# A change to a kernel

A Trainium2 kernel in raw Bass for eight cores. Each change is traced through the code before it is run; then its result is given, and at the end why.

## The inputs

From the reference program:

~~~python
kernel_name = 'mk_seq_postln_d2_jaxref_1024_09e852'
~~~

The reference program's inputs, by name, type and shape, before any split over the cores:

~~~text
L0_attn_x: float32 [8, 2048, 1024]
L0_attn_wq: float32 [1024, 256]
L0_attn_bq: float32 [256]
L0_attn_wqc: float32 [256, 896]
L0_attn_bqc: float32 [896]
L0_attn_wqr: float32 [1024, 128]
L0_attn_bqr: float32 [128]
L0_attn_wkv: float32 [1024, 256]
L0_attn_bkv: float32 [256]
L0_attn_wkr: float32 [1024, 128]
L0_attn_bkr: float32 [128]
L0_attn_wkc: float32 [256, 896]
L0_attn_bkc: float32 [896]
L0_attn_wv: float32 [256, 1024]
L0_attn_bv: float32 [1024]
L0_attn_wo: float32 [1024, 1024]
L0_attn_bo: float32 [1024]
L0_ffn_Wg: float32 [1024, 32]
L0_ffn_W1: float32 [32, 1024, 512]
L0_ffn_W2: float32 [32, 512, 1024]
L0_ffn_W3: float32 [32, 1024, 512]
L0_ffn_Ws1: float32 [1024, 1024]
L0_ffn_Ws2: float32 [1024, 1024]
L0_ffn_Ws3: float32 [1024, 1024]
L1_attn_wq: float32 [64, 1024]
L1_attn_wk: float32 [64, 1024]
L1_attn_wv: float32 [64, 1024]
L1_attn_wo: float32 [1024, 64]
L1_ffn_w_gate: int32 [3072, 1024]
L1_ffn_w_up: int32 [3072, 1024]
L1_ffn_w_down: int32 [1024, 3072]
~~~

## The kernel

This version passes the check below. Parts that the changes do not touch are left out, as marked.

~~~python
import math
import numpy as np
import ml_dtypes
import concourse.bass as bass
import concourse.mybir as mybir
from concourse.bass import IndirectOffsetOnAxis
from concourse.bass_utils import run_bass_kernel_spmd
F32 = mybir.dt.float32
BF16 = mybir.dt.bfloat16
I32 = mybir.dt.int32
U32 = mybir.dt.uint32
U8 = mybir.dt.uint8
# ... lines 13 to 15 left out
S = 2048
# ... lines 17 to 27 left out
for _c, _dd in UNITS:
    FIRST.append(FIRST[-1] + 4 * (_c + 1))
NSTEP = FIRST[-1]
STEP = []
for _u, (_c, _dd) in enumerate(UNITS):
    for _kb in range(4 * (_c + 1)):
        STEP.append((_u, _c, _dd, _kb))
MASKED = [0]
for _u, _c, _dd, _kb in STEP:
    MASKED.append(MASKED[-1] + (_kb >= 4 * _c))
# ... lines 38 to 40 left out
for _p in range(NSTEP // 2):
    SUMMED.append(SUMMED[-1] + (_p not in PAIR_LAST))
# ... lines 43 to 46 left out
AFTER = {q: p for p, q in enumerate(BEFORE) if q is not None}
# ... lines 48 to 51 left out
HSLOT = {u: i % 2 for i, u in enumerate(SWI)}
BANK = {"b0": 0, "b1": 1, "b2": 2, "b3": 3, "b4": 4, "b5": 5, "f6": 6, "f7": 7,
# ... lines 54 to 61 left out
def loads(p):
    if source(p)[0] in ("sh", "direct"):
        return [("wd", p, i) for i in range(6)]
    return [("wl", p)]
# ... lines 66 to 73 left out
def outproj_items(tt):
    out = []
    for hf in range(2):
        out += [([("op", tt, hf, i)], i == 3) for i in range(4)]
        out[-1][0].append(("oe", tt, hf))
# ... lines 79 to 84 left out
def norm_one(c):
    ta, tb, tc, td = [4 * c + i for i in range(4)]
    op = {tt: outproj_items(tt) for tt in (ta, tb, tc, td)}
    rt = {tt: router_items(tt) for tt in (ta, tb, tc, td)}
    for i in range(3):
        op[tc][i][0].append(("L1", ta, i))
        rt[ta][2 * i][0].append(("L1", tc, i))
    op[tc][5][0].append(("L2", ta))
    op[tc][6][0].append(("L3", ta))
    op[td][2][0].append(("L2", tb))
    op[td][4][0].append(("L3", tb))
    for late, tt in ((tb, tc), (tc, td)):
        rt[late][4][0].append(("L2", tt))
        rt[late][5][0].append(("L3", tt))
    if c:
        op[tb][0][0].insert(0, ("R2", c - 1))
        op[tb][4][0].insert(0, ("R3", c - 1))
        op[tb][6][0].append(("pl", 8 * c - 8))
        op[tb][7][0].append(("pl", 8 * c - 7))
        op[tb] = op[tb][:4] + [([("RX", c - 1), ("pf", c - 1)], True), ([], True)] + op[tb][4:] + slot_table(c - 1)
    out = op[ta] + op[tb] + op[tc] + op[td] + rt[ta] + rt[tb] + rt[tc] + rt[td]
    if c == 2:
        out += [([("R2", c)], True), ([], True), ([], True), ([("RX", c), ("pf", c)], True), ([], True)]
        out += [([("R3", c)], True), ([], True), ([("pl", 8 * c), ("pl", 8 * c + 1)], True)] + slot_table(c)
    return out
def slot_table(c):
    out = [([("hot", 8 * c + i)] + ([("pl", 8 * c + i + 2)] if i < 6 else []), False) for i in range(7)]
    return out + [([("hot", 8 * c + 7), ("tb", c)], True)]
def attention_steps(seq):
# ... lines 114 to 134 stand in the diff
    for c in range(NCH):
        e = FIRST[8 * c + 8]
        put(e + 2, ("SE", c), ("EV", 8 * c + 7))
        if c < 3:
            for i in range(4):
                put(e + 3 + (i if c else i // 2), ("RQ", c, i))
            put(e + (7 if c else 5), ("HL", c))
    queue, held, spread = [], False, []
    for g in range(NSTEP + 3):
        if g < NSTEP:
            seq.append(("S", g))
        if g >= 4 and g % 2 == 0:
            seq += [("X", g - 4), ("X", g - 3), ("SM", (g - 4) // 2)]
        seq += fixed.get(g, [])
        for c in range(3):
            if g == FIRST[8 * c + 8] + (10 if c else 8):
                spread = [("BC", c, dd) for dd in range(8)]
        if spread and not held:
            it = spread.pop(0)
            seq += [it, ("NO",) + it[1:]]
            if not spread:
                queue += norm_one(it[1])
        elif g % 2 or spread:
            for items, closed in queue[:2]:
                seq += items
                held = not closed
# ... lines 161 to 163 left out
def tail_steps(seq):
    def flat(slots):
        return [it for items, closed in slots for it in items]
    def gu(c, m):
        return [("gu", SH0, c, m)]
    def up(c, m):
        return [("up", SH0, c, m)]
    def dn(c, m):
        return [("dn", SH0, c, 2 * m), ("dn", SH0, c, 2 * m + 1)]
    def rows(tt):
        return [("tp", tt, 0, 0), ("tp", tt, 0, 1), ("te", tt, 0), ("tp", tt, 1, 0), ("tp", tt, 1, 1), ("te", tt, 1),
                ("xt", tt)]
    def logits(tt):
        return [("rt", tt, 0), ("rt", tt, 1), ("rl", tt)]
    def fold(tt):
        return [("rm", tt), ("re", tt)]
    seq += [("lt", c) for c in range(3)]
    seq += [("RQ", 3, i) for i in range(4)] + [("HL", 3)] + gu(0, 0) + gu(0, 1)
    for dd in range(8):
        seq += [("BC", 3, dd), ("NO", 3, dd)]
        if dd % 2:
            seq += [("ly3", 12 + dd // 2)]
        if dd == 4:
            seq += up(0, 0)
    seq += up(0, 1) + gu(0, 2) + [("cast", 14)] + loads(1)
# ... lines 189 to 195 stand in the diff
    seq += [("R2", 3)] + gu(2, 0) + [("RX", 3), ("pf", 3)] + up(2, 0) + gu(2, 1) + [("R3", 3)]
    seq += [("pl", 24), ("pl", 25)] + up(2, 1) + gu(2, 2)
    for j in range(24, 32):
        seq += [("hot", j)] + ([("pl", j + 2)] if j < 30 else [])
        if j == 25:
            seq += up(2, 2) + gu(2, 3)
        if j == 27:
            seq += up(2, 3) + dn(1, 1)
        if j == 29:
            seq += dn(1, 2) + dn(1, 3)
# ... lines 206 to 212 stand in the diff
def expert_steps(seq):
    late = loads(AFTER[0])
    for e in range(EXP):
        for m in range(4):
            seq.append(("eg", e, m))
            if e and m < 3:
                seq += [("ed", e - 1, 2 * m), ("ed", e - 1, 2 * m + 1), ("sc", 3 * (e - 1) + m)]
            if e + 1 < EXP and m < 3:
                b = 3 * (e + 1) + m
                seq.append(("tr", b))
                if b + NXG < NBLK:
                    seq.append(("gt", b + NXG))
            if e and m == 2:
                late += loads(AFTER[e]) if e in AFTER and AFTER[e] < FF0 else []
                if e == 27:
                    seq += [("lx2", c) for c in range(3)]
            take = 1 + m % 2
            seq += late[:take]
            late = late[take:]
    return late
def combine_steps(seq, late):
    for c in range(NCH):
        for m in range(4):
            seq.append(("gu", SH1, c, m))
            if c == 0:
# ... lines 238 to 241 left out
            else:
# ... lines 243 to 245 left out
                if (c, m) == (1, 1):
                    seq += late + loads(AFTER[31])
                if (c, m) == (2, 0):
                    seq += loads(AFTER[32])
    for tt in range(12, 16):
        combine_tile(seq, tt)
    seq += loads(AFTER[SH1])
    seq += [("Q", 0), ("M2b", 15), ("t2", 14), ("kv", 13), ("kv", 14), ("t2", 15), ("Q", 1), ("My", 15),
            ("kv", 15), ("en",), ("Q", 2), ("LM", 0), ("LM", 1), ("Q", 3)]
def combine_tile(seq, tt):
    for hf in range(2):
        seq.append(("dc", tt, hf))
    if tt + NYR < 16:
        seq.append(("yl", tt + NYR))
    seq.append(("M2a", tt))
    if tt >= 1:
        seq.append(("M2b", tt - 1))
    if tt >= 2:
        seq.append(("t2", tt - 2))
    if tt >= 3:
        seq.append(("kv", tt - 3))
def last_steps(seq):
# ... lines 268 to 271 left out
    for tt in range(4):
# ... lines 273 to 276 left out
    for i, (p, c) in enumerate(FFN_UNITS):
        for m in range(4):
            seq.append(("gu", p, c, m))
            tt = 4 * c + 4 + m
            if p == FF0 and c < 3:
                if m >= 2:
                    seq.append(("t3", tt - 2))
                seq += out(tt)
                if m:
                    seq.append(("N2b", tt - 1))
            if p == FF0 + 1 and c < 3:
                seq += [[("N2b", 4 * c + 7), ("t3", 4 * c + 6)], [("t3", 4 * c + 7)], [], []][m]
            if i:
                q, b = FFN_UNITS[i - 1]
                seq += [("dn", q, b, 2 * m), ("dn", q, b, 2 * m + 1)]
                if q == NPASS - 1:
                    seq.append(("Za", 4 * b + m))
                    if 4 * b + m:
                        seq.append(("Zb", 4 * b + m - 1))
                if m == 3 and b == 3 and q in AFTER:
                    seq += loads(AFTER[q])
    for t in range(4):
        seq += [("dn", NPASS - 1, 3, 2 * t), ("dn", NPASS - 1, 3, 2 * t + 1), ("Za", 12 + t), ("Zb", 11 + t)]
    seq.append(("Zb", 15))
def build_sequence():
    seq = []
    for c in range(NCH):
        seq += [("A", c, m) for m in (4, 5)] + [("RP", c, nm) for nm in "qk"] \
            + [("A", c, m) for m in range(4)] + [("G7", c)] + ([("B", c - 2)] if c >= 2 else [])
        if c + 2 < NCH:
# ... lines 307 to 321 stand in the diff
    combine_steps(seq, late)
    last_steps(seq)
    return seq
SEQ = build_sequence()
class SelfSem:
    def __init__(self, eng, handle):
        self.eng = eng
        self.handle = handle
        self.n = 0
    def mark(self, instr):
        self.n += 1
        return instr.then_inc(self.handle, 1)
    def wait(self):
        self.eng.wait_ge(self.handle, self.n)
class Kern:
    def __init__(self):
        nc = bass.Bass("TRN2", target_bir_lowering=False, dynamic_dma_scratch_size=8192)
        self.nc = nc
        self.sems = {}
        self.filled = {}
        self.taken = {}
        self.done = {}
        d = {}
        def din(name, shape, dt=F32):
            d[name] = nc.dram_tensor(name, shape, dt, kind="ExternalInput").ap()
        def dmid(name, shape, dt):
# ... lines 348 to 370 left out
        def sb(name, shape, dt):
            return nc.alloc_sbuf_tensor(name, shape, dt).ap()
        self.psum = nc.alloc_psum_tensor("psum", [128, 4096], F32).ap()
        self.bA = sb("bA_s", [128, 6], F32)
        self.bqc = sb("bqc_s", [128, 7], F32)
        self.bkc = sb("bkc_s", [128, 7], F32)
        self.tri = sb("tri_s", [128, 128], BF16)
        self.upper = sb("upper_s", [128, 128], BF16)
        self.identb = sb("identb_s", [128, 128], BF16)
        self.identf = sb("identf_s", [128, 128], F32)
        self.normsel = sb("normsel_s", [128, 64], BF16)
        self.sumsel = sb("sumsel_s", [128, 60], BF16)
        self.pairsel = sb("pairsel_s", [128, 64], BF16)
        self.diagsel = sb("diagsel_s", [128, 8], F32)
        self.iota = sb("iota_s", [128, 128], F32)
        self.number = sb("number_s", [128, 64], F32)
        self.wg = sb("wg_s", [128, 256], F32)
        self.foldsel = sb("foldsel_s", [128, 32], F32)
        self.negmb = sb("negmb", [128, 32], F32)
        self.nr = sb("nr", [128, 8], F32)
        self.diag = sb("diag", [128, 8], F32)
        self.mhalf = sb("mhalf", [128, 1], F32)
        self.st = sb("st", [128, 4 * 24], F32)
        self.lgc = sb("lgc", [128, 128], F32)
        self.m8 = sb("m8", [128, 32], F32)
        self.ix8 = sb("ix8", [128, 32], U32)
        self.ixf = sb("ixf", [128, 16], F32)
        self.t4 = sb("t4", [128, 16], F32)
        self.se = sb("se", [128, 4], F32)
        self.pos = sb("pos", [128, 16], F32)
        self.jj = sb("jj", [128, 16], F32)
        self.lane = sb("lane", [128, 16], F32)
        self.blk = sb("blk", [128, 16], F32)
# ... lines 404 to 410 stand in the diff
        return self.scr[:, off:off + elems * size].bitcast(dt)
    def memory(self):
        f = lambda off, n: self.at(off, n, F32)
        h = lambda off, n: self.at(off, n, BF16)
        self.y = f(0, 16 * 1024).rearrange("p (t d) -> p t d", t=16)
        self.wA = h(0, 6 * 1024).rearrange("p (m k n) -> p m k n", m=6, k=8)
        self.wc = {"k": h(12288, 1792).rearrange("p (k n) -> p k n", k=2),
# ... lines 418 to 425 stand in the diff
        self.k = h(98304, 32 * 512).rearrange("p (c d n) -> p c d n", c=4, d=8)
        self.v = h(131072, 128 * 128).rearrange("p (t d n) -> p t d n", t=16, d=8)
        self.wo = h(163840, 8192).rearrange("p (k n) -> p k n", k=8)
        self.sq = h(163840, 16 * 512).rearrange("p (i n) -> p i n", i=16)
        self.cos = [f(180224 + 4096 * i, 512) for i in range(2)]
        self.sin = [f(182272 + 4096 * i, 512) for i in range(2)]
        self.rot = {"q": f(188416, 512), "k": f(190464, 512)}
        self.rope = {"q": f(192512, 512), "k": f(194560, 512)}
        self.E = [h(180224 + 2048 * i, 1024).rearrange("p (i n) -> p i n", i=2) for i in range(NE)]
        self.xb = [h(o, 1024) for o in (190464, 206848)]
        self.hot = [f(190464 + 1024 * i, 256).rearrange("p (s n) -> p s n", s=2) for i in range(2)]
        self.val = [f(192512 + 1536 * i, 384).rearrange("p (s w b) -> p s w b", s=2, w=2) for i in range(2)]
        self.xtf = [f(o, 1024).rearrange("p (k n) -> p k n", k=8) for o in (192512, 90112)]
        self.sub = f(192512, 128)
        self.oh = h(193024, 512)
        self.tmp = f(194048, 512)
        self.xtb = [h(o, 1024).rearrange("p (k n) -> p k n", k=8) for o in (196608, 208896)]
        self.bo_f = f(196608, 1024)[64:65, :]
        self.biassel = h(203776, 128)[64:128, :]
        self.lgt = f(198656, 128)
        self.mtot = f(199168, 32)
        self.bo2 = h(200704, 1024)[64:128, :]
        self.ones = f(202752, 128)
        self.rec = f(203776, 512)[0:64, :]
        self.hl = h(205824, 512)
        self.xT = h(98304, 16 * 1024).rearrange("p (t k n) -> p t k n", t=16, k=8)
# ... lines 452 to 469 left out
        self.kv = h(94208, 2048).rearrange("p (t n) -> p t n", t=16)
# ... lines 471 to 476 left out
    def bank(self, slot, n=1):
        b = BANK[slot]
        return self.psum[:, b * 512:(b + n) * 512]
    def take(self, slot, key):
        n = self.taken.get(slot, 0)
        self.taken[slot] = n + 1
        self.filled[key] = (slot, n + 1)
        return n, self["free_" + slot], self["full_" + slot]
    def use(self, key):
        slot, n = self.filled[key]
        return self["full_" + slot], n, self["free_" + slot], slot
    def stats(self, tt):
        return self.st[:, (tt % 4) * 24:(tt % 4) * 24 + 24]
def pass_end(p):
    if SH0 < p < SH1:
        return ("ed", p - 1, 5)
    return ("dc", 15, 1) if p == SH1 else ("dn", p, 3, 7)
def fslot(i):
    return "f6" if i % 2 == 0 else "f7"
def xtf(K, tt):
    return K.xtf[tt % 2 if tt >= 12 else 0]
def filler(tt, i):
    return "f7" if tt < 12 else fslot(i)
def wait_pass(K, eng, p):
    if BEFORE[p] is not None:
        full, n, free, slot = K.use(pass_end(BEFORE[p]))
        eng.wait_ge(full, n)
    elif p == 1:
        eng.wait_ge(K["ctx"], NSTEP)
    elif p == 2:
        eng.wait_ge(K["ctx"], NSTEP)
        full, n, free, slot = K.use(("op", 15, 1))
        eng.wait_ge(full, n)
    elif p == 3:
# ... lines 511 to 522 stand in the diff
    for k in range(8):
        if order == 0 and k % 4 == 0:
            t.wait_ge(K["xt%d_%d" % (c % 2, k // 4)], 16 * (c // 2 + 1))
        mm = t.matmul(K.bank(slot), K.wA[:, m, k, :], x[:, k, :], start=(k == 0), stop=(k == 7))
    mm.then_inc(full, 1)
def pe_value(K, t, c, j):
    tt, hf = j // 2, j % 2
    if c == 0 and j == 0:
        t.wait_ge(K["wv"], 16)
# ... lines 532 to 543 stand in the diff
    nm, m = ("k", i) if i < 7 else ("q", i - 7)
    if c == 0 and i == 0:
# ... lines 546 to 559 stand in the diff
    mm.then_inc(full, 1)
def pe_norms(K, t, c, w, h):
    slot = "f7" if c == 3 else fslot(w)
    if h == 0:
        n, free, full = K.take(slot, ("N", c, w))
        if c == 0 and w == 0:
            t.wait_ge(K["const"], 16 * 14)
        if n:
            t.wait_ge(free, n)
    t.wait_ge(K["sq" + "qk"[w]], 8 * c + 4 * h + 4)
    for j in range(4):
        mm = t.matmul(K.bank(slot)[32 * j:32 * j + 32, :], K.normsel[:, 32 * h:32 * h + 32],
                      K.sq[:, 8 * w + 4 * h + j, :], start=(h == 0), stop=(h == 1))
    if h == 1:
        mm.then_inc(K["full_" + slot], 1)
def pe_bound(K, t, c):
    n, free, full = K.take("f7", ("B", c))
    t.wait_ge(free, n)
    t.wait_ge(K["diag"], c + 1)
# ... lines 579 to 587 stand in the diff
    j = max(kb - 4 * c, 0)
    ps = K.psum[:, (g % 2) * 1024:(g % 2 + 1) * 1024].rearrange("p (i n) -> p i n", i=2)
    for i in range(2):
        po = 64 * i
        mm = t.matmul(ps[:, i, 128 * j:512],
                      K.k[po:po + 64, kb // 4, dd, (kb % 4) * 128:(kb % 4 + 1) * 128],
                      K.q[po:po + 64, c, dd, 128 * j:512], start=True, stop=True)
    mm.then_inc(K["score"], 1)
def pe_context(K, t, g):
    u, c, dd, kb = STEP[g]
    nkb = 4 * (c + 1)
    if kb >= 4 * c:
# ... lines 600 to 607 stand in the diff
        mm = t.matmul(ps[64 * i:64 * i + 64, 128 * j:512], K.v[:, kb, dd, 64 * i:64 * i + 64],
                      K.E[g % NE][:, i, 128 * j:512], start=(kb == 0), stop=(kb == nkb - 1))
    mm.then_inc(K["ctx"], 1)
def pe_sums(K, t, pair):
    u, c, dd, kb = STEP[2 * pair]
    if dd == 0 and kb == 0:
        n, free, full = K.take("f6", ("SM", c))
        t.wait_ge(free, n)
    sel = K.sumsel[:, 28 - 4 * dd:60 - 4 * dd]
    for odd in (1, 0):
        j = max(kb + odd - 4 * c, 0)
        for i in range(2):
            row = 64 * odd + 32 * i
            mm = t.matmul(K.bank("f6")[row:row + 32, 128 * j:512], sel,
                          K.E[(2 * pair + odd) % NE][:, i, 128 * j:512],
                          start=(dd == 0 and kb == 0), stop=(dd == 7 and kb + 2 == 4 * (c + 1)))
    mm.then_inc(K["full_f6" if pair in PAIR_LAST else "summed"], 1)
def pe_broadcast(K, t, c, dd):
    slot = "f7" if c < 3 else fslot(dd)
    n, free, full = K.take(slot, ("BC", c, dd))
    t.wait_ge(free, n)
    t.wait_ge(K["hl"], c + 1)
    for i in range(2):
        r = 32 * i + 4 * dd
        mm = t.matmul(K.bank(slot)[64 * i:64 * i + 64, :], K.pairsel[:, r:r + 1].broadcast_to([128, 64]),
                      K.hl, start=True, stop=True)
# ... lines 634 to 642 left out
    slot = filler(tt, hf)
    if i == 0:
        n, free, full = K.take(slot, ("op", tt, hf))
# ... lines 646 to 650 left out
        mm = t.matmul(K.bank(slot), K.q[:, c, k, r * 128:(r + 1) * 128],
                      K.wo[:, k, hf * 512:(hf + 1) * 512], start=False, stop=(k == 7))
# ... lines 653 to 655 left out
    slot = filler(tt, hf)
    if i == 0:
        n, free, full = K.take(slot, ("tp", tt, hf))
# ... lines 659 to 663 left out
        mm = t.transpose(K.bank(slot)[:, j * 128:(j + 1) * 128], K.y[:, tt, k * 128:(k + 1) * 128],
                         K.identf)
    if i == 1:
        mm.then_inc(K["full_" + slot], 1)
def pe_router(K, t, tt, i):
    slot = filler(tt, tt)
    if i == 0:
        n, free, full = K.take(slot, ("rt", tt))
        t.wait_ge(free, n)
        for hf in range(2):
            f, m, evacuated, s = K.use(("tp", tt, hf))
            t.wait_ge(evacuated, m)
    for j in range(4):
        k = 4 * i + j
        mm = t.matmul(K.bank(slot)[32 * j:32 * j + 32, 0:128], K.wg[:, k * 32:(k + 1) * 32], xtf(K, tt)[:, k, :],
                      start=(i == 0), stop=(i == 1))
# ... lines 680 to 683 left out
    slot = filler(4 * c, 1)
    if i == 0:
        n, free, full = K.take(slot, ("tb", c))
# ... lines 687 to 689 left out
        mm = t.matmul(K.bank(slot)[:, 0:192], K.hot[j % 2][:, q, :], K.val[j % 2][:, q, :, :],
                      start=(i == 0 and q == 0), stop=(i == 7 and q == 1))
    mm.then_inc(K["full_" + slot if i == 7 else "placed"], 1)
def pe_router_fold(K, t, tt):
    slot = filler(tt, tt + 1)
    n, free, full = K.take(slot, ("rm", tt))
    t.wait_ge(free, n)
    f, m, evacuated, s = K.use(("rt", tt))
    t.wait_ge(evacuated, m)
    t.matmul(K.bank(slot)[:, 0:32], K.lgt, K.foldsel, start=True, stop=True).then_inc(full, 1)
def pe_prefix(K, t, c):
    slot = filler(4 * c, 0)
    n, free, full = K.take(slot, ("pf", c))
    t.wait_ge(free, n)
    t.wait_ge(K["M"], c + 1)
    ones = K.sumsel[:, 28:29].broadcast_to([128, 128])
    for r in range(4):
        o = K.bank(slot)[:, r * 32:(r + 1) * 32]
        mm = t.matmul(o, K.upper, K.M[:, r * 32:(r + 1) * 32], start=True, stop=False)
        for s in range(r):
            mm = t.matmul(o, ones, K.M[:, s * 32:(s + 1) * 32], start=False, stop=False)
        mm = t.matmul(o, ones, K.mrun, start=False, stop=True)
    mm.then_inc(full, 1)
def act_proj(K, a, c, m):
    full, n, free, slot = K.use(("A", c, m))
# ... lines 715 to 721 stand in the diff
    full, n, free, slot = K.use(("C", c, i))
    a.wait_ge(full, n)
    dst = K.k[:, c, m, :] if nm == "k" else K.q[:, c, m, :]
    b = K.bkc if nm == "k" else K.bqc
    a.activation(dst, K.bank(slot), AF.Gelu, bias=b[:, m:m + 1]).then_inc(free, 1)
def act_rope_gelu(K, a, c):
    a.wait_ge(K["roped"], 2 * c + 2)
    a.activation(K.q[:, c, 7, :], K.rope["q"], AF.Gelu).then_inc(K["g7"], 1)
    a.activation(K.k[:, c, 7, :], K.rope["k"], AF.Gelu).then_inc(K["g7"], 1)
def act_exp(K, a, g):
    u, c, dd, kb = STEP[g]
    a.wait_ge(K["score"], g + 1)
    if dd == 0 and kb == 0:
        full, n, copied, slot = K.use(("B", c))
        a.wait_ge(copied, n)
    if g >= NE:
        pair = (g - NE) // 2
        if pair in PAIR_LAST:
            full, n, copied, slot = K.use(("SM", PAIR_LAST[pair]))
            a.wait_ge(full, n)
        else:
            a.wait_ge(K["summed"], SUMMED[pair + 1])
    j = max(kb - 4 * c, 0)
    ps = K.psum[:, (g % 2) * 1024:(g % 2 + 1) * 1024].rearrange("p (i n) -> p i n", i=2)
    a.activation(K.E[g % NE][:, :, 128 * j:512], ps[:, :, 128 * j:512], AF.Exp,
# ... lines 747 to 766 left out
def dve_rope(K, v, c, nm):
    m = 4 if nm == "q" else 5
    full, n, free, slot = K.use(("A", c, m))
    if c == 0 and nm == "q":
        v.wait_ge(K["bias"], 16 * 4)
    if nm == "q":
# ... lines 773 to 776 left out
    ps, sin, r, x = K.bank(slot), K.sin[c % 2], K.rot[nm], K.rope[nm]
# ... lines 778 to 782 left out
def dve_value(K, v, c, j):
    tt, hf = 4 * c + j // 2, j % 2
    full, n, free, slot = K.use(("V", c, j))
# ... lines 786 to 789 left out
def dve_square(K, v, c, dd):
    if dd < 7:
        full, n, free, slot = K.use(("C", c, dd))
# ... lines 793 to 795 left out
    if c and dd == 0:
        full, n, free, slot = K.use(("N", c - 1, 1))
# ... lines 798 to 800 left out
def dve_norm_max(K, v, own, c, w):
    full, n, free, slot = K.use(("N", c, w))
# ... lines 803 to 812 left out
    full, n, free, slot = K.use(("B", c))
    v.wait_ge(full, n)
    v.tensor_copy(K.negmb[:, c * 8:(c + 1) * 8], K.bank(slot)[:, 0:8]).then_inc(free, 1)
def dve_mask(K, v, g):
    u, c, dd, kb = STEP[g]
    j = kb - 4 * c
# ... lines 819 to 822 left out
def dve_evac(K, v, u):
# ... lines 824 to 826 left out
        full, n, normed, slot = K.use(("BC", c - 1, dd))
        v.wait_ge(normed, n)
    v.tensor_copy(K.cx[:, dd, :], K.bank("d%d" % (4 + u % 2))).then_inc(K["cxe"], 1)
def dve_sums(K, v, c):
    full, n, free, slot = K.use(("SM", c))
# ... lines 832 to 842 left out
    full, n, free, slot = K.use(("SM", c))
# ... lines 844 to 849 left out
        full, n, free, slot = K.use(("BC", c - 1, 7))
# ... lines 851 to 854 left out
def dve_norm(K, v, c, dd):
    full, n, free, slot = K.use(("BC", c, dd))
    v.wait_ge(full, n)
    v.wait_ge(K["cxe"], 8 * c + dd + 1)
# ... lines 859 to 866 left out
def dve_outproj(K, v, tt, hf):
    full, n, free, slot = K.use(("op", tt, hf))
    if hf == 0:
        v.wait_ge(K["ly%d" % (tt // 4) if tt < 12 else "ly3_%d" % (tt - 12)], 16)
# ... lines 871 to 908 left out
    full, n, free, slot = K.use(("tp", tt, hf))
# ... lines 910 to 921 left out
        full, n, free, slot = K.use(("tp", tt, hf))
# ... lines 923 to 928 left out
        full, n, copied, slot = K.use(("tb", 2))
# ... lines 930 to 934 left out
    full, n, free, slot = K.use(("tp", tt, 1))
# ... lines 936 to 942 left out
        full, n, free, slot = K.use(("tp", tt, hf))
# ... lines 944 to 946 left out
    full, n, free, slot = K.use(("rt", tt))
# ... lines 948 to 953 left out
    full, n, free, slot = K.use(("pf", c))
# ... lines 955 to 979 left out
    v.scalar_tensor_tensor(K.lane, K.jj, -128.0, K.pos, ALU.mult, ALU.add).then_inc(K["slot"], 1)
# ... lines 981 to 999 left out
    full, n, free, slot = K.use(("tb", c))
# ... lines 1001 to 1005 left out
    prior, m, added, s = K.use(("tb", c - 1))
# ... lines 1007 to 1020 left out
    full, n, free, slot = K.use(("rm", tt))
# ... lines 1022 to 1025 left out
        full, n, free, slot = K.use(("rm", 4 * c + r))
# ... lines 1027 to 1055 left out
def pe_gate_up(K, t, p, c, m):
    s = SET[p]
    if m == 0:
# ... lines 1059 to 1066 left out
        elif p == FF0:
            for tt in (4 * c + 2, 4 * c + 3):
                full, n, evacuated, slot = K.use(("t3", tt))
                t.wait_ge(evacuated, n)
    slot = "p%d" % (m % 2)
    n, free, full = K.take(slot, ("gu", p, c, m))
# ... lines 1073 to 1082 left out
def pe_down(K, t, p, c, j):
# ... lines 1084 to 1090 left out
    slot = "d%d" % (4 + hf)
    n, free, full = K.take(slot, ("dn", p, c, j))
    if n:
        t.wait_ge(free, n)
    else:
        t.wait_ge(K["cxe"], 32)
    for k in range(4):
        mm = t.matmul(K.bank(slot), hb[:, k, r * 128:(r + 1) * 128],
                      K.w2[s][:, k, hf * 512:(hf + 1) * 512], start=(k == 0), stop=(k == 3))
# ... lines 1100 to 1108 left out
    slot = "d%d" % (4 + hf)
    n, free, full = K.take(slot, ("dc", tt, hf))
    t.wait_ge(free, n)
    for k in range(4):
        mm = t.matmul(K.bank(slot), hb[:, k, r * 128:(r + 1) * 128],
                      K.w2[s][:, k, hf * 512:(hf + 1) * 512], start=(k == 0), stop=False)
    t.wait_ge(K["yr%d" % (tt % NYR)], 16 * (tt // NYR + 1))
    for j in range(4):
        mm = t.matmul(K.bank(slot), K.identb, K.yr[tt % NYR][:, j, hf * 512:(hf + 1) * 512], start=False, stop=(j == 3))
    mm.then_inc(full, 1)
def pe_expert_gate_up(K, t, e, m):
    p = e + 1
    s = SET[p]
    if m == 0:
        t.wait_ge(K[LOADED[p][0]], LOADED[p][1])
        for b in (3 * e + 1, 3 * e + 2):
            full, n, evacuated, slot = K.use(("tr", b))
            t.wait_ge(evacuated, n)
    slot = "p%d" % (m % 2)
    n, free, full = K.take(slot, ("eg", e, m))
# ... lines 1129 to 1144 left out
    slot = "d%d" % (4 + hf)
    n, free, full = K.take(slot, ("ed", e, j))
    t.wait_ge(free, n)
    for k in range(4):
        mm = t.matmul(K.bank(slot), hb[:, k, r * 128:(r + 1) * 128],
                      K.w2[s][:, k, hf * 512:(hf + 1) * 512], start=(k == 0), stop=(k == 3))
    mm.then_inc(full, 1)
def pe_rows(K, t, b):
    slot = fslot(b)
    n, free, full = K.take(slot, ("tr", b))
# ... lines 1155 to 1157 left out
        mm = t.transpose(K.bank(slot).bitcast(BF16)[:, k * 128:(k + 1) * 128],
                         K.xg[b % NXG][:, k * 128:(k + 1) * 128], K.identb)
    mm.then_inc(full, 1)
def pe_rows_back(K, t, tt, norm):
    slot = "d%d" % (4 + tt % 2) if norm == 3 and tt < 4 else fslot(tt)
    n, free, full = K.take(slot, ("t%d" % norm, tt))
# ... lines 1164 to 1166 left out
        mm = t.transpose(K.bank(slot).bitcast(BF16)[:, k * 128:(k + 1) * 128],
                         K.xb2[tt % 2][:, k * 128:(k + 1) * 128], K.identb)
    mm.then_inc(full, 1)
def pe_keyval(K, t, tt):
    slot = fslot(tt)
    n, free, full = K.take(slot, ("kv", tt))
    t.wait_ge(free, n)
    f, m, evacuated, s = K.use(("t2", tt))
    t.wait_ge(evacuated, m)
# ... lines 1176 to 1178 left out
        mm = t.matmul(K.bank(slot)[:, 0:128], K.xT[:, tt, k, :], K.l1wkv[:, k, :],
                      start=(k == 0), stop=(k == 7))
    mm.then_inc(full, 1)
def pe_query(K, t, c):
    slot = "d%d" % (4 + c % 2)
    n, free, full = K.take(slot, ("Q", c))
    t.wait_ge(free, n)
    for tt in (4 * c + 2, 4 * c + 3):
        f, m, evacuated, s = K.use(("t2", tt))
        t.wait_ge(evacuated, m)
    o = K.bank(slot)[0:64, :].rearrange("p (t n) -> p t n", t=4)
    for k in range(8):
        mm = t.matmul(o, K.l1wq[:, k, :], K.xT[:, 4 * c:4 * c + 4, k, :], start=(k == 0), stop=(k == 7))
    mm.then_inc(full, 1)
def pe_energy(K, t):
    n, free, full = K.take("p0", ("en",))
    t.wait_ge(free, n)
    for tt in (14, 15):
        f, m, evacuated, s = K.use(("kv", tt))
        t.wait_ge(evacuated, m)
    for tt in range(16):
        mm = t.matmul(K.bank("p0")[0:64, 0:64], K.kv[:, tt, 64:128], K.kv[:, tt, 0:64],
                      start=(tt == 0), stop=(tt == 15))
    mm.then_inc(full, 1)
def pe_linear_map(K, t, hf):
    slot = fslot(hf)
    n, free, full = K.take(slot, ("LM", hf))
    t.wait_ge(free, n)
    f, m, evacuated, s = K.use(("en",))
    t.wait_ge(evacuated, m)
    t.matmul(K.bank(slot)[0:64, :], K.en, K.l1wo[:, hf * 512:(hf + 1) * 512], start=True,
             stop=True).then_inc(full, 1)
def pe_linear_out(K, t, tt, hf):
    slot = lslot(tt, hf)
    n, free, full = K.take(slot, ("ou", tt, hf))
    t.wait_ge(free, n)
    f, m, evacuated, s = K.use(("LM", hf))
    t.wait_ge(evacuated, m)
    f, m, evacuated, s = K.use(("Q", tt // 4))
    t.wait_ge(evacuated, m)
# ... lines 1219 to 1221 left out
    full, n, free, slot = K.use(("gu", p, c, m))
# ... lines 1223 to 1229 left out
    full, n, free, slot = K.use(("eg", e, m))
# ... lines 1231 to 1234 left out
    full, n, free, slot = K.use(("tr", b))
# ... lines 1236 to 1242 left out
    full, n, free, slot = K.use(("ed", e, j))
# ... lines 1244 to 1257 left out
    full, n, free, slot = K.use(("t3", tt - 2) if tt >= 2 else ("t2", tt + 14))
# ... lines 1259 to 1267 left out
    full, n, free, slot = K.use(("t%d" % norm, tt))
# ... lines 1269 to 1272 left out
    full, n, free, slot = K.use(("Q", c))
# ... lines 1274 to 1277 left out
    full, n, free, slot = K.use(("LM", 1))
# ... lines 1279 to 1288 left out
    full, n, free, slot = K.use(("gu", p, c, m))
# ... lines 1290 to 1292 left out
def dve_down(K, v, p, c, j):
    full, n, free, slot = K.use(("dn", p, c, j))
    tt, hf = 4 * c + j // 2, j % 2
# ... lines 1296 to 1302 left out
    else:
        f, m, added, s = K.use(("dn", p - 1, c, j))
# ... lines 1305 to 1314 left out
    full, n, free, slot = K.use(("eg", e, m))
# ... lines 1316 to 1322 left out
    full, n, free, slot = K.use(("ed", e, j))
# ... lines 1324 to 1332 left out
def dve_combine(K, v, tt, hf):
    full, n, free, slot = K.use(("dc", tt, hf))
    f, m, added, s = K.use(("dn", SH0, tt // 4, 2 * (tt % 4) + hf))
# ... lines 1336 to 1342 left out
    full, n, free, slot = K.use(("ou", tt, hf))
# ... lines 1344 to 1361 left out
    prior = ("t%d" % norm, tt - 2) if tt >= 2 else ("t%d" % (norm - 1), tt + 14)
    if prior in K.filled:
        full, n, free, slot = K.use(prior)
# ... lines 1365 to 1367 left out
def dve_keyval(K, v, tt):
    full, n, free, slot = K.use(("kv", tt))
    v.wait_ge(full, n)
    v.tensor_copy(K.kv[:, tt, :], K.bank(slot)[:, 0:128]).then_inc(free, 1)
def dve_energy(K, v):
    full, n, free, slot = K.use(("en",))
# ... lines 1374 to 1376 left out
    full, n, free, slot = K.use(("LM", 0))
# ... lines 1378 to 1404 left out
def tensor_program(K, t):
    for it in SEQ:
        kind, at = it[0], it[1:]
        if kind == "A":
            pe_proj(K, t, *at)
        elif kind == "V":
# ... lines 1411 to 1413 left out
        elif kind == "N":
# ... lines 1415 to 1439 left out
        elif kind == "dn":
# ... lines 1441 to 1451 left out
        elif kind == "kv":
# ... lines 1453 to 1461 left out
def scalar_program(K, a):
    for it in SEQ:
        kind, at = it[0], it[1:]
        if kind == "A" and at[1] < 4:
# ... lines 1466 to 1474 left out
        elif kind == "L2" and at[0] >= 12:
# ... lines 1476 to 1502 left out
def vector_program(K, v):
    own = SelfSem(v, K["dve"])
    v.memset(K.mrun, 0.0)
    for it in SEQ:
# ... lines 1507 to 1511 left out
        elif kind == "V":
# ... lines 1513 to 1517 left out
        elif kind == "NQ":
            dve_norm_max(K, v, own, at[0], 0)
        elif kind == "NM":
# ... lines 1521 to 1538 left out
        elif kind == "L1":
            dve_norm1_stats(K, v, own, *at)
        elif kind == "L2" and at[0] < 12:
# ... lines 1542 to 1562 left out
        elif kind == "dn":
# ... lines 1564 to 1570 left out
        elif kind in ("M2a", "N2a", "Za"):
            dve_aggregate(K, v, at[0], {"M": 2, "N": 3, "Z": 4}[kind[0]])
        elif kind == "M2b" or (kind == "N2b" and at[0] >= 4):
            dve_norm_row(K, v, at[0], 2 if kind == "M2b" else 3)
        elif kind == "kv":
# ... lines 1576 to 1589 left out
def pool_square(K, g, c, dd):
    if dd < 7:
        full, n, free, slot = K.use(("C", c, 7 + dd))
# ... lines 1593 to 1595 left out
    if c and dd == 0:
        full, n, free, slot = K.use(("N", c - 1, 0))
# ... lines 1598 to 1600 left out
def pool_bound(K, g, own, c):
    for w in range(2):
        full, n, free, slot = K.use(("N", c, w))
# ... lines 1604 to 1612 left out
        full, n, free, slot = K.use(("B", c - 1))
        g.wait_ge(full, n)
    g.tensor_scalar(K.diag, K.diagsel, nr(6), None, ALU.mult).then_inc(K["diag"], 1)
def pool_cast(K, g, k):
    if k >= 2:
        g.wait_ge(K["cast%d" % (k % 2)], 16 * (k // 2))
    if k == 14:
        g.wait_ge(K["ly3_1"], 16)
    g.dma_start(K.stage[k], K.d["wex"][STAGED[k]],
                max_dma_last_dim=4096).then_inc(K["cast%d" % (k % 2)], 16)
# ... lines 1623 to 1631 left out
        full, n, free, slot = K.use(("gu", SH0, 3, 3))
        g.wait_ge(full, n)
    g.memset(K.xg[i], 0.0).then_inc(K["xgz"], 1)
def pool_gather(K, g, b):
# ... lines 1636 to 1644 left out
        full, n, free, slot = K.use(("tr", b - NXG))
        g.wait_ge(full, n)
    g.indirect_dma_start(K.xg[b % NXG], None, K.xn1, IndirectOffsetOnAxis(K.token[:, b:b + 1], 0),
                         bounds_check=K.edge["rows"], oob_is_err=False).then_inc(K["xg%d" % (b % NXG)], 16)
def pool_scatter(K, g, b):
    for hf in range(2):
        full, n, evacuated, slot = K.use(("ed", b // 3, 2 * (b % 3) + hf))
        g.wait_ge(evacuated, n)
# ... lines 1653 to 1655 left out
def pool_weights(K, g, p, i):
    s, (kind, w) = SET[p], source(p)
    if p == SH0 and i in (0, 4):
        full, n, free, slot = K.use(("op", 7 if i == 0 else 11, 1))
# ... lines 1660 to 1662 left out
    src = K.d["wsh" if kind == "sh" else "wex"][w][:, 2048 * i:2048 * (i + 1)]
    if i < 4:
        g.dma_start(K.w13f[s][:, 2048 * i:2048 * (i + 1)], src).then_inc(K[LOADED[p][0]], 16)
    else:
        g.dma_start(K.w2f[s][:, 2048 * (i - 4):2048 * (i - 3)], src).then_inc(K[LOADED[p][3]], 16)
# ... lines 1668 to 1679 left out
def gpsimd_program(K, g):
    own = SelfSem(g, K["pool"])
    K.edge = {"rows": g.to_reg(S - 1), "pairs": g.to_reg(4 * S - 1)}
# ... lines 1683 to 1692 left out
    for it in SEQ:
        kind, at = it[0], it[1:]
        if kind == "lx":
            full, n, free, slot = K.use(("A", at[0] - 2, 3))
# ... lines 1697 to 1702 left out
        elif kind == "NM":
            pool_bound(K, g, own, *at)
        elif kind == "lwo":
            for w in range(2):
                full, n, free, slot = K.use(("N", 3, w))
                g.wait_ge(full, n)
            g.dma_start(K.wo, K.d["wo"].rearrange("p (k n) -> p k n", k=8)).then_inc(K["wo"], 16)
        elif kind == "cast":
            pool_cast(K, g, *at)
        elif kind == "gt":
# ... lines 1713 to 1721 left out
        elif kind in ("M2a", "N2a", "Za"):
            pool_rstd(K, g, own, at[0], {"M": 2, "N": 3, "Z": 4}[kind[0]])
def sync_rope_tables(K, s, c):
    s.dma_start(K.cos[c % 2], K.d["ropecos"][:, c * 512:(c + 1) * 512]).then_inc(K["cs%d" % (c % 2)], 16)
    s.dma_start(K.sin[c % 2], K.d["ropesin"][:, c * 512:(c + 1) * 512]).then_inc(K["cs%d" % (c % 2)], 16)
def sync_constants(K, s):
    d = K.d
    for i in range(2):
        s.wait_ge(K["xt0_%d" % i], 16)
    s.dma_start(K.normsel, d["normsel"]).then_inc(K["const"], 16)
    s.dma_start(K.ones, d["ones"]).then_inc(K["const"], 16)
    s.dma_start(K.diagsel, d["diagsel"]).then_inc(K["const"], 16)
    s.dma_start(K.sumsel, d["sumsel"]).then_inc(K["const"], 16)
    s.dma_start(K.pairsel, d["pairsel"]).then_inc(K["const"], 16)
    s.dma_start(K.tri, d["tri"]).then_inc(K["const"], 16)
    s.dma_start(K.upper, d["upper"]).then_inc(K["const"], 16)
    s.dma_start(K.identb, d["identb"]).then_inc(K["const"], 16)
    s.dma_start(K.identf, d["identf"]).then_inc(K["const"], 16)
    s.dma_start(K.iota, d["iota"]).then_inc(K["const"], 16)
    s.dma_start(K.number, d["number"]).then_inc(K["const"], 16)
    s.dma_start(K.wg, d["wg"]).then_inc(K["const"], 16)
    s.dma_start(K.biassel, d["biassel"]).then_inc(K["const"], 16)
    s.dma_start(K.foldsel, d["foldsel"]).then_inc(K["const"], 16)
    sync_rope_tables(K, s, 1)
    s.dma_start(K.bo_f, d["bo"]).then_inc(K["bo"], 16)
def sync_rows_in(K, s, c):
# ... lines 1748 to 1753 stand in the diff
    s.dma_start(K.y[:, 4 * c:4 * c + 4, :],
                K.d["xr"].rearrange("(t p) d -> p t d", p=128)[:, 4 * c:4 * c + 4, :]).then_inc(
                    K["ly%d" % c], 16)
def sync_last_rows_in(K, s, tt):
    full, n, normed, slot = K.use(("BC", 3, 2 * (tt - 12) + 1))
    s.wait_ge(normed, n)
    full, n, normed, slot = K.use(("BC", 3, 2 * (tt - 12)))
    s.wait_ge(normed, n)
    s.dma_start(K.y[:, tt, :], K.d["xr"][tt * 128:(tt + 1) * 128, :]).then_inc(K["ly3_%d" % (tt - 12)], 16)
def sync_weights(K, s, p):
    wait_pass(K, s, p)
    k = STAGED.index(p - 1)
    s.wait_ge(K["cast%d" % (k % 2)], 16 * (k // 2 + 1))
    s.dma_start(K.w13f[SET[p]], K.stage[k][:, 0:8192]).then_inc(K[LOADED[p][0]], 16)
    s.dma_start(K.w2f[SET[p]], K.stage[k][:, 8192:12288]).then_inc(K[LOADED[p][3]], 16)
def sync_tokens(K, s, c, again):
    if not again:
        s.wait_ge(K["score"], FIRST[31] + 4 * (c + 1))
        for i in range(2):
            s.wait_ge(K["x1s%d" % i], 16 * (2 * c + 2))
    elif c < 3:
        full, n, free, slot = K.use(("ed", 26, 5))
        s.wait_ge(full, n)
    else:
        for i in range(NOG):
# ... lines 1779 to 1786 left out
        full, n, free, slot = K.use(("dc", tt - NYR, 1))
# ... lines 1788 to 1790 left out
def sync_program(K, s):
# ... lines 1792 to 1798 left out
    for it in SEQ:
# ... lines 1800 to 1803 left out
        elif kind == "ly":
# ... lines 1805 to 1807 left out
        elif kind == "L2":
# ... lines 1809 to 1832 left out
    K = Kern()
# ... lines 1834 to 1852 left out
def prep_shared(inputs):
    f = np.float32
    bf = ml_dtypes.bfloat16
    a = {nm: np.asarray(inputs["L0_attn_" + nm], f) for nm in
# ... lines 1857 to 1891 left out
    w = {nm: np.asarray(inputs["L0_ffn_" + nm], f) for nm in ("Wg", "W1", "W2", "W3", "Ws1", "Ws2", "Ws3")}
# ... lines 1893 to 1898 left out
    gate, up = (np.asarray(inputs["L1_ffn_w_" + nm]).T for nm in ("gate", "up"))
# ... lines 1900 to 1902 left out
    l1 = {nm: np.asarray(inputs["L1_attn_" + nm], f).T for nm in ("wq", "wk", "wv", "wo")}
# ... lines 1904 to 1907 left out
def kernel(**inputs):
    x = np.asarray(inputs["L0_attn_x"], np.float32)
    shared = prep_shared(inputs)
    K = build_program()
    in_maps = []
    for c in range(8):
# ... lines 1914 to 1917 left out
        in_maps.append(m)
    res = run_bass_kernel_spmd(K.nc, in_maps, core_ids=list(range(8)))
    return np.stack([np.asarray(r["y_out"]) for r in res.results], axis=0)
~~~

## The check

Each version is built for the chip and then run in the instruction-level simulator with its race detector on. The run must end, and the outputs must be finite and agree with the reference within bounds. A version can fail by a data race, a semaphore race, a deadlock, NaN or inf, wrong values, a read of memory that it has not written, or a refusal by the build. The simulator fills memory that was never written with NaN and refuses most reads of bytes that still belong to an earlier tile.

## Change 1, to the kernel above

~~~diff
--- before.py
+++ after.py
@@ -114,21 +114,20 @@
     fixed = {}
     def put(g, *items):
         fixed.setdefault(g, []).extend(items)
-    put(12, *[("N", 3, 0, h) for h in range(2)], ("NQ", 3))
-    put(14, *[("N", 3, 1, h) for h in range(2)])
-    put(15, ("NM", 3))
+    for k in range(24):
+        put(1 + 3 * k // 2, ("V", 1 + k // 8, k % 8))
+    put(9, *[("N", 3, 0, h) for h in range(2)], ("NQ", 3))
+    put(12, *[("N", 3, 1, h) for h in range(2)], ("NM", 3))
     put(3, ("B", 2))
-    put(18, ("lwo",))
+    put(13, ("lwo",), ("cast", 2))
     put(24, ("B", 3))
-    put(19, ("cast", 2))
-    put(22, ("cast", 3))
-    for k in range(4, 10):
-        put(46 + 25 * (k - 4), ("cast", k))
+    put(40, ("ly", 1), ("ly", 2))
+    for k in range(3, 11):
+        put(20 + 20 * (k - 3), ("cast", k))
     put(188, *[("wd", SH0, i) for i in range(4)])
-    for k in range(10, 13):
-        put(206 + 25 * (k - 10), ("cast", k))
+    for k in range(11, 14):
+        put(200 + 22 * (k - 11), ("cast", k))
     put(270, ("wd", SH0, 4), ("wd", SH0, 5))
-    put(288, ("cast", 13))
     for u in range(31):
         if u % 8 != 7:
             put(FIRST[u + 1] + 2, ("EV", u))
@@ -189,7 +188,7 @@
     seq += flat(outproj_items(12)) + up(0, 2) + gu(0, 3) + flat(outproj_items(13))
     seq += [("L1", 12, i) for i in range(3)] + up(0, 3) + gu(1, 0)
     seq += flat(outproj_items(14)) + [("L3", 12), ("L2", 12), ("L3", 13)] + dn(0, 0) + flat(outproj_items(15))
-    seq += loads(2) + rows(12) + [("L2", 13)] + dn(0, 1) + rows(13) + [("L1", 14, i) for i in range(3)]
+    seq += loads(2) + [("cast", 15)] + rows(12) + [("L2", 13)] + dn(0, 1) + rows(13) + [("L1", 14, i) for i in range(3)]
     seq += up(1, 0) + gu(1, 1) + logits(12) + [("L3", 14), ("L2", 14)] + dn(0, 2) + fold(12) + logits(13)
     seq += [("L3", 15)] + up(1, 1) + dn(0, 3) + fold(13) + rows(14) + [("L2", 15)] + gu(1, 2) + rows(15)
     seq += logits(14) + up(1, 2) + gu(1, 3) + fold(14) + logits(15) + up(1, 3) + dn(1, 0) + fold(15)
@@ -206,7 +205,7 @@
     seq += [("tb", 3)] + [("gt", b) for b in range(4)] + loads(3)
     for m in range(4):
         seq += gu(3, m) + up(3, m) + dn(2, m)
-    seq += [("gt", 4), ("gt", 5), ("cast", 15)]
+    seq += [("gt", 4), ("gt", 5)]
     seq += dn(3, 0) + dn(3, 1) + dn(3, 2) + dn(3, 3)
     for b in range(3):
         seq += [("tr", b), ("gt", b + NXG)]
@@ -307,15 +306,13 @@
             seq.append(("lx", c + 2))
         if c == 1:
             seq += [("cast", 0), ("cast", 1)]
-        for j in range(8):
-            seq.append(("V", c, j))
-            if c and j % 2:
-                seq.append(("N", c - 1, j // 4, j // 2 % 2))
-        if c:
-            seq += [("NQ", c - 1), ("NM", c - 1)]
+        if c == 0:
+            seq += [("V", 0, j) for j in range(8)]
+        else:
+            seq += [("N", c - 1, w, h) for w in range(2) for h in range(2)] + [("NQ", c - 1), ("NM", c - 1)]
         for i in range(14):
             seq.append(("C", c, i))
-    seq += [("ly", 0), ("ly", 1), ("ly", 2)]
+    seq += [("ly", 0)]
     attention_steps(seq)
     tail_steps(seq)
     late = expert_steps(seq)
@@ -404,7 +401,7 @@
         self.wt = sb("wt", [128, 16], F32)
         self.M = sb("M", [128, 128], BF16)
         self.mrun = sb("mrun", [128, 32], BF16)
-        self.scr = sb("scratch", [128, 210944], U8)
+        self.scr = sb("scratch", [128, 212992], U8)
         self.memory()
     def at(self, off, elems, dt):
         size = 2 if dt == BF16 else 4
@@ -418,8 +415,10 @@
                    "q": h(15872, 1792).rearrange("p (k n) -> p k n", k=2)}
         self.wv = h(19456, 2048).rearrange("p (k n) -> p k n", k=2)
         self.xt = [h(23552 + 8192 * i, 4096).rearrange("p (k n) -> p k n", k=8) for i in range(2)]
-        self.lat = {"kv": h(39936, 1024).rearrange("p (k n) -> p k n", k=2),
-                    "q": h(41984, 1024).rearrange("p (k n) -> p k n", k=2)}
+        self.lat = {("kv", c): h(o, 1024).rearrange("p (k n) -> p k n", k=2)
+                    for c, o in enumerate((39936, 206848, 208896, 210944))}
+        for c in range(4):
+            self.lat["q", c] = h(41984, 1024).rearrange("p (k n) -> p k n", k=2)
         self.bv_b = f(44032, 1024)
         self.cx = f(49152, 8 * 512).rearrange("p (d n) -> p d n", d=8)
         self.q = h(65536, 32 * 512).rearrange("p (c d n) -> p c d n", c=4, d=8)
@@ -511,12 +510,14 @@
         eng.wait_ge(K["score"], NSTEP)
         full, n, free, slot = K.use(("gu", SH0, 2, 3))
         eng.wait_ge(full, n)
+def p_slot(c, i):
+    return "b%d" % ((i if c == 0 else 28 + 20 * (c - 1) + (i if i < 6 else i - 8)) % 6)
 def pe_proj(K, t, c, m):
     x = K.xt[c % 2]
     if c == 0:
         t.wait_ge(K["wA%d" % m], 16)
     order = (m - 4) % 6
-    slot = "b%d" % ((28 * c + order) % 6)
+    slot = p_slot(c, order)
     n, free, full = K.take(slot, ("A", c, m))
     if n:
         t.wait_ge(free, n)
@@ -532,12 +533,12 @@
     if j == 0:
         full, n, evacuated, slot = K.use(("A", c, 1))
         t.wait_ge(evacuated, n)
-    slot = "b%d" % ((28 * c + 6 + j) % 6)
+    slot = p_slot(0, 6 + j) if c == 0 else "f7"
     n, free, full = K.take(slot, ("V", c, j))
     if n:
         t.wait_ge(free, n)
     for k in range(2):
-        mm = t.matmul(K.bank(slot), K.lat["kv"][:, k, tt * 128:(tt + 1) * 128],
+        mm = t.matmul(K.bank(slot), K.lat["kv", c][:, k, tt * 128:(tt + 1) * 128],
                       K.wv[:, k, hf * 512:(hf + 1) * 512], start=(k == 0), stop=(k == 1))
     mm.then_inc(full, 1)
 def pe_content(K, t, c, i):
@@ -546,14 +547,17 @@
         t.wait_ge(K["wkc"], 16)
     if c == 0 and i == 7:
         t.wait_ge(K["wqc"], 16)
+    if i == 0 and c:
+        full, n, evacuated, slot = K.use(("A", c, 1))
+        t.wait_ge(evacuated, n)
     if i == 7:
         full, n, evacuated, slot = K.use(("A", c, 3))
         t.wait_ge(evacuated, n)
-    slot = "b%d" % ((28 * c + 14 + i) % 6)
+    slot = p_slot(c, 14 + i)
     n, free, full = K.take(slot, ("C", c, i))
     if n:
         t.wait_ge(free, n)
-    src = K.lat["kv"] if nm == "k" else K.lat["q"]
+    src = K.lat["kv" if nm == "k" else "q", c]
     for k in range(2):
         mm = t.matmul(K.bank(slot), K.wc[nm][:, k, m * 128:(m + 1) * 128], src[:, k, :],
                       start=(k == 0), stop=(k == 1))
@@ -579,9 +583,10 @@
     t.matmul(K.bank("f7")[:, 0:8], K.ones, K.diag, start=True, stop=True).then_inc(full, 1)
 def pe_score(K, t, g):
     u, c, dd, kb = STEP[g]
+    if g < 2:
+        for b in (2 * g, 2 * g + 1):
+            t.wait_ge(K["free_b%d" % b], K.taken["b%d" % b])
     if g == 0:
-        for b in range(6):
-            t.wait_ge(K["free_b%d" % b], K.taken["b%d" % b])
         t.wait_ge(K["g7"], 8)
     if g >= 2:
         t.wait_ge(K["exp"], g - 1)
@@ -600,8 +605,11 @@
         t.wait_ge(K["msk"], MASKED[g + 1])
     else:
         t.wait_ge(K["exp"], g + 1)
-    if kb == 0 and u >= 2:
-        t.wait_ge(K["cxe"], u - 1)
+    if kb == 0:
+        if u < 2:
+            t.wait_ge(K["free_b%d" % (4 + u)], K.taken["b%d" % (4 + u)])
+        else:
+            t.wait_ge(K["cxe"], u - 1)
     j = max(kb - 4 * c, 0)
     ps = K.bank("d%d" % (4 + u % 2))
     for i in range(2):
@@ -715,7 +723,7 @@
     a.wait_ge(full, n)
     if c == 0 and m == 0:
         a.wait_ge(K["bias"], 16 * 4)
-    a.activation(K.lat["kv" if m < 2 else "q"][:, m % 2, :], K.bank(slot), AF.Gelu,
+    a.activation(K.lat["kv" if m < 2 else "q", c][:, m % 2, :], K.bank(slot), AF.Gelu,
                  bias=K.bA[:, m:m + 1]).then_inc(free, 1)
 def act_content(K, a, c, i):
     nm, m = ("k", i) if i < 7 else ("q", i - 7)
@@ -1748,6 +1756,7 @@
     if c == 0:
         full, n, free, slot = K.use(("C", 3, 13))
         s.wait_ge(full, n)
+    if c == 1:
         for j in (6, 7):
             full, n, evacuated, slot = K.use(("V", 3, j))
             s.wait_ge(evacuated, n)
~~~

### Trace

1. The hunks, in order.
   - `attention_steps`: V(1..3, j) move into attention. N(3)/NQ/NM move to g=9 and 12, lwo and cast 2 to 13, ly 1 and 2 to 40. Casts 3 to 13 are re-timed.
   - `tail_steps` (two hunks): cast 15 moves up, next to `loads(2)`.
   - `build_sequence`: only V(0) stays in the projection phase. N(c-1) becomes one block before C(c). Only `("ly", 0)` remains there.
   - `scratch`: 210944 to 212992 bytes.
   - `lat`: keyed by (kind, c). kv 1 to 3 sit at 206848, 208896 and 210944.
   - `p_slot`, `pe_proj`, `pe_value`: new b0..b5 numbering; V for c>=1 uses PSUM slot f7.
   - `pe_content`: new wait on A(c,1), new source key.
   - `pe_score`, `pe_context`: the bank waits are split.
   - `act_proj`: the destination key.
   - `sync_rows_in`: the V(3) waits move from c=0 to c=1.

2. Space. Before `scr`, the printed tensors total 5820 bytes per partition: constants through `foldsel` 3688, `negmb` through `mhalf` 196, `st` through `blk` 1552, `wt`, `M` and `mrun` 384. Rounding each to 32 bytes gives 5888. Adding 212992 gives 218880. The Trainium skill's SBUF page gives 224 KiB = 229376 active bytes, less the DMA scratch. This kernel asks for 8192, leaving about 221,000. The margin is about 2,100 bytes, so it fits. A 16 KiB carveout would leave about 208 KiB and would already refuse the old 210944 + 5888, so that reading does not apply.

3. New `lat` bytes. Each view is 1024 bf16 = 2048 bytes, so the last ends at 212992, exactly the tensor's end. `hl` ends at 205824 + 1024 = 206848 and does not overlap. `xb[1]` is 206848..208896 (kv 1) and `xtb[1]` is 208896..210944 (kv 2). Can the norm code write these while V still reads? V number k sits at g = 1 + 3k//2: k=0 at 1, 7 at 11, 8 at 13, 15 at 23, 16 at 25, 23 at 35. `norm_one(0)` is queued only after its BC items, which begin at g=40. Its chain starts with `op` matmuls behind V on the tensor queue, where the Trainium skill says matmuls complete in program order. DVE has itself consumed every V by then. This closes. Other buffers in lines 452 to 476 are left out.

4. Who writes `lat["kv", c]`? `act_proj` for m=0,1 writes the same key. `pe_value` at j=0 waits on A(c,1) evacuated. C(c,0) now comes before V(c) for c>=1, and the added `if i == 0 and c:` wait covers it. A(c,0) precedes A(c,1) on the scalar queue. For c=0, V(0,0) still precedes C(0,0). `lat["q", c]` is one shared buffer: A(c,2) is written only after `full` of a PE matmul following C(c-1,13), so the WAR is closed. The V slice uses `tt = j // 2`, 0..3, so columns stop at 512.

5. Slots. For c=0, i runs 0..27. For c=1, A takes 28..33 and C (i=14..27 minus 8) takes 34..47; c=2 begins at 48, c=3 at 68. The numbering is contiguous and each take waits its slot's earlier `free`. No collision.

6. f7 during attention. Sequence: V k=0 (g=1), V k=1 (2), B(2) (3), V k=2..5 (4,5,7,8), N(3,0) (9), V k=6,7 (10,11), N(3,1) (12), V k=8 (13), ..., V k=15 (23), B(3) (24), V k=16 (25), ..., V k=23 (35), BC(0,0) (40). Both halves of each N are adjacent, so no V splits an accumulation. Every take waits the previous `free`. f6 is used by N(c,0) for c<3 only before attention; SM(0) takes it at g=4 after a free wait.

7. Could DVE and PE block each other over f7? PE at V k waits on DVE's copy of V k-1. DVE may hold a mask of step g first, needing exp(g), which for g>=NE needs a pair's sums. NE and the mask's place are in left-out lines. With five E slots, pair (g-5)//2 is issued at loop 2*((g-5)//2)+4 <= g-1, before that V. On the printed order no cycle appears.

8. Norm chain. `pool_bound` for c waits B(c-1) full: NM(1) follows B(0) in c=2, NM(2) follows B(1) in c=3, NM(3) at 12 follows B(2) at 3, and B(3) at 24 follows NM(3). `dve_square` and `pool_square` at dd=0 wait on N(c-1), and the N block now precedes C(c) on PE. N(c-1) waits only for squares of C(c-1). No cycle. `lwo` at 13 waits both N(3) results before overwriting `sq`.

9. Removed score waits. Score 0 writes banks 0 and 1, score 1 banks 2 and 3; `for b in (2 * g, 2 * g + 1)` matches. Banks 4 and 5 are first written by X of u=0 and u=1, which wait `free_b4` and `free_b5` at kb=0. `K.taken` is final by then because V no longer takes b slots in attention. Did the old wait also cover K/Q writes? Score 0 reads chunk 0, whose slots were reused and therefore waited on, and g7 >= 8 stays. Chunk 3's k and q are read long after X of u=1.

10. Does X see `K.v`? `pe_context` has no V wait in print. V(0)'s slots were reused by C with free waits. V(1,7) at g=11 is waited by N(3,1)'s take at 12, while chunk 1 contexts start at loop 36. V(2,7) is waited at 25 and chunk 2 starts after step 96. V(3,7) is waited by BC(0,0) at 40. All close.

11. `y` loads. ly 0 writes 0..16384: `wA`, `wc k` and the head of `wc q`, all covered by C(3,13) full. `wv` (19456..23552) lies in y chunk 1, `bv_b` (44032..48128) in chunk 2. ly 1 waits V(3,6) and V(3,7) evacuated; ly 2 follows on the same sync queue. Both stand at g=40, after V's last item at 35. First use of ly1 is output tile 4, after step 96. Closed.

12. Casts. The order stays 0..15: 2 at 13, 3..10 at 20..160, 11..13 at 200, 222, 244, then 14 and 15 in the tail. Each waits for k-2 on the same semaphore, so `sync_weights` thresholds stay unambiguous. The definition of `K.stage` is left out; moving cast 15 earlier shows no printed conflict.

13. Weighing. No step leaves a fault. The riskiest new access is V(3) reading `wv` and `bv_b` during attention under the later `y` loads, closed by `if c == 1:` with `for j in (6, 7):`. Next is the f7 sharing, closed by its free waits. The residue is left-out buffer offsets and a space margin of about 2,100 bytes. The forecast is a pass.

Verdict before the run: it passes the check (chance of passing: 86 in 100).

### Result

The version passed the check. It also gave the right result on a Trainium2 chip.

## Why change 1 passed

A near version failed with a data race:

~~~text
RaceCondition: Single-core race (core 0)
READ(scratch) without proper synchronization with prior op WRITE(scratch) which is Activation instruction #21, but this READ is only synchronized with Activation instructions through #20.
Prior Instruction I-16998 : ACT Activation out=[dt.bfloat16@scratch_set+103424:[[106496, 128], [1, 512]]] in=[dt.float32@psum_set:[[4096, 128], [1, 512]], dt.float32@bA_s_set:[[6, 128], [1, 1]], 1, 0] func=ActivationFunctionType.Gelu  update:S[free_b0]++1
[cut]
~~~

From that version to this one:

~~~diff
--- before.py
+++ after.py
@@ -548,4 +548,7 @@
     if c == 0 and i == 7:
         t.wait_ge(K["wqc"], 16)
+    if i == 0 and c:
+        full, n, evacuated, slot = K.use(("A", c, 1))
+        t.wait_ge(evacuated, n)
     if i == 7:
         full, n, evacuated, slot = K.use(("A", c, 3))
~~~

Moving `("V", c, j)` for c >= 1 into attention also moves a guard. In the earlier kernel `pe_value` at `j == 0` waited for A(c,1) to be evacuated. V(c,0) stood before C(c,0) on the tensor queue, so that one wait also covered C's read of the kv latents. In this version C(c,0) comes first, and its slot's `free` wait concerns only an older bank user.

`pe_content` therefore carries `if i == 0 and c:` with `t.wait_ge(evacuated, n)` for `("A", c, 1)`. A(c,0) precedes A(c,1) on ScalarE's queue, which the Trainium skill's PSUM page calls strict FIFO.

The near version lacks only those lines. Its message names a write at bf16 element 103424, byte 206848: `lat["kv", 1]`, first half. The bias starts at `bA` column 0, and `update:S[free_b0]++1` fits `p_slot(1, 2)`, 30 % 6 = 0. The writer is thus A(1,0). The reader is cut; likely it is C(1,0), whose slot is 34 % 6 = 4, so its free wait is on b4, last taken by A(1,4). The deciding rule is the message's: a read must be synchronized with the earlier write.

The trace in hindsight. Step 4 decided it: it saw that C(c,0) now precedes V(c) and named the added wait, whose absence the near version's run punishes. Step 10 is false in "V(2,7) is waited at 25": V(2,7) is k=15 at g=23, and the next taker of f7 is B(3), so the free wait falls at 24. Also in step 10, "chunk 2 starts after step 96" should be at step 96, since FIRST[16] = 32 + 64. Neither alters its conclusion. Step 8 is false in "waits only for squares of C(c-1)": `pe_norms` also waits for its slot's `free` and, at c = 0, for `const`; the run ended, so these closed no cycle. Step 7's "five E slots" is a guess, because NE is left out. Step 12 rested on the unseen `K.stage`, and step 3 left out the buffers in the omitted lines. The result settles those doubts and the space sum for this version: it built, passed the simulator and gave the right result on the chip.

To carry over. When a block that opens with a wait is moved behind another consumer of the same buffer on one queue, check that the consumer now in front carries that wait itself; its own bank-free wait need not cover the operand's writer.
